# A change to a kernel

A Trainium2 kernel in raw Bass. Each change is traced through the code before it is run; then its result is given, and at the end why.

## The inputs

From the reference program:

~~~python
kernel_name = 'mk_adj_resnorm_d4_adj_r2_ca4e2f'
~~~

The reference program's inputs, by name, type and shape:

~~~text
x: float32 [1354, 256]
adj: float32 [1354, 1354]
L0_gnn_weight: float32 [256, 256]
L1_gnn_W_sa: float32 [256, 256]
L1_gnn_a_sa: float32 [1, 512]
L1_gnn_W_gcnb: float32 [256, 256]
L1_gnn_b_gcnb: float32 [256]
L1_gnn_Wa: float32 [1, 512]
L1_gnn_ba: float32 [1]
L1_gnn_Wb: float32 [1, 512]
L1_gnn_bb: float32 [1]
L2_gnn_W: float32 [256, 256]
L2_gnn_b: float32 [256]
L3_gnn_W_stack: float32 [2, 256, 512]
~~~

## The kernel

This version passes the check below. Parts that the changes do not touch are left out, as marked.

~~~python
from contextlib import ExitStack
import concourse.bass as bass
from concourse import mybir
F32 = mybir.dt.float32
BF16 = mybir.dt.bfloat16
F32R = mybir.dt.float32r
ALU = mybir.AluOpType
ACT = mybir.ActivationFunctionType
AX = mybir.AxisListType
P = 128
BANK = 512
LN_EPS = 1e-5
ATTN_EPS = 1e-5
SLOPE = 0.01
MASKED = -3.0e38
class Count:
    def __init__(self, sem):
        self.sem = sem
class Own:
    def __init__(self, eng, sem):
        self.eng, self.sem, self.n = eng, sem, 0
    def mark(self, ins):
        self.n += 1
        ins.then_inc(self.sem, 1)
        return self.n
    def link(self, ins):
        self.eng.wait_ge(self.sem, self.mark(ins))
def gnn_stack(nc, x, adj, w0, w_sa, a_sa, w_gcn, b_gcn, wa, ba, wb, bb, w2, b2, w3, out):
    N, D = x.shape
    T = -(-N // P)
    FULL = N // P
    TAIL = N - FULL * P
    NP = T * P
    KD = D // P
    assert D == 2 * P and T - FULL == 1 and w3.shape[0] == 2
    CH = [(c, min(c + BANK, N)) for c in range(0, N, BANK)]
    NC = len(CH)
    EB = BANK // P
    BANKS_T = -(-T // EB)
    RING = 4
    MASKS = 6
    PARTS = 3
    XW = [6, 7, 3, 4, 5, 6]
    QB = [(0, 1), (2, 3), (5, 0), (0, 1), (0, 1), (2, 3)]
    SB = [0, 1, 4]
    G = 2 * NC
    LEAD_S = 4
    CROSS = 2 * EB
    WB = [5, 7, 5, 7, 5, 7, 5, 7, 5, 6, 5]
    XB = [5, 2, 3]
    FIN4 = {0: 0, 4: 1, 8: 2}
    FIN5 = {0: 3, 5: 4, 10: 5}
    def kk(k):
        return P if k < FULL else TAIL
    def grp(g):
        return g * EB, min(g * EB + EB, T)
    ctx = ExitStack()
    with ctx:
        ctx.enter_context(nc.allow_non_contiguous_dma(reason="weight vectors as columns"))
        def sb(name, shape, dt=F32):
            return ctx.enter_context(nc.sbuf_tensor(name, shape, dt))
        def sem(name):
            return Count(ctx.enter_context(nc.semaphore(name)))
        adjT = sb("adjT", [P, T, NP])
        x_all = sb("x_all", [P, T, D])
        xs = sb("xs", [P, 2, D])
        vbuf = sb("vbuf", [P, 4, D])
        ident = sb("ident", [P, P])
        identb = sb("identb", [P, P], BF16)
        ones = sb("ones", [P, P])
        GATE = -(-KD * (D + 2) * 4 // 32) * 32
        old = sb("old", [P, GATE // 4 + 3 * KD * D])
        old_base = nc.sbuf_base - GATE - 12 * KD * D
        def early(name, offset, shape):
            return nc.alloc_sbuf_tensor_at(name, shape, F32, offset=old_base + offset)
        Wg = early("Wg", 0, [P, KD, D + 2])
        Wsa = early("Wsa", GATE, [P, KD, D])
        ubc = early("ubc", GATE + 4 * KD * D, [P, 2, D])
        wabc = early("wabc", GATE + 8 * KD * D, [P, 2, D])
        rm = early("rm", 0, [P, 2, BANK])
        es = early("es", 8 * BANK, [P, 2, BANK])
        W2 = sb("W2", [P, KD, D])
        W2_base = nc.sbuf_base - KD * D * 4
        W3 = sb("W3", [P, 2, KD, 2 * D])
        W3_base = nc.sbuf_base - 16 * KD * D
        ucol = sb("ucol", [P, 2, KD])
        b1b = sb("b1b", [P, D])
        b2b = sb("b2b", [P, D])
        babb = sb("babb", [P, 2])
        nsl = sb("nsl", [P, T])
        nsr = sb("nsr", [P, T])
        xdot = sb("xdot", [P, T, 2])
        attraw = sb("attraw", [P, T, 2])
        att_t = sb("att_t", [P, T, 2])
        att = sb("att", [P, T, 2])
        dg = sb("dg", [P, 4, P])
        deg = sb("deg", [P, T])
        rowdeg = sb("rowdeg", [P, T])
        rdeg = sb("rdeg", [P, T])
        brow = sb("brow", [P, T])
        dent = sb("dent", [P, T])
        coef = sb("coef", [P, T])
        nhalf = sb("nhalf", [P, 1])
        stats = sb("stats", [P, 4, 6])
        mv = sb("mv", [P, 4, 2])
        veps = sb("veps", [P, 4, 1])
        rstd = sb("rstd", [P, 4, 1])
        rden = sb("rden", [P, G, EB])
        idle = sb("idle", [P, 1])
        negmax = sb("negmax", [P, EB])
        dots = sb("dots", [P, 2, D])
        dots_base = nc.sbuf_base - 8 * D
        LONG = NP * 4
        SLOT = T * D * 4
        FEAT = -(-T * 2 * (D + 2) * 4 // 32) * 32
        at_e, at_z = 0, FEAT
        at_h, at_x, at_p = at_z + SLOT, at_z + 2 * SLOT, at_z + 3 * SLOT
        at_n = at_p + SLOT
        at_s = at_n + LONG
        at_m = at_s + LONG
        at_g = at_m + 3 * LONG
        at_w = at_g + 2 * NP * 2
        END = at_w + 2 * KD * D * 4
        sb("arena", [P, END // 4])
        base = nc.sbuf_base - END
        def at(name, offset, shape, dt=F32):
            return nc.alloc_sbuf_tensor_at(name, shape, dt, offset=base + offset)
        adj_rows = at("adj_rows", 0, [P, 3, NP])
        hi = at("hi", 3 * LONG, [P, PARTS, T, P], F32R)
        lo = at("lo", 6 * LONG, [P, PARTS, T, P], F32R)
        xw = at("xw", 9 * LONG, [P, T, D], F32R)
        pos = at("pos", 11 * LONG, [P, T, D], BF16)
        posT = at("posT", 12 * LONG, [P, KD, NP], BF16)
        KB = 2 * KD * D
        w0n = at("w0n", 13 * LONG, [P, KD, D])
        w0s = at("w0s", 13 * LONG + 2 * KB, [P, KD, D], BF16)
        w0neg = at("w0neg", 13 * LONG + 3 * KB, [P, KD, D], BF16)
        w0T = at("w0T", 13 * LONG + 4 * KB, [P, KD, D], BF16)
        a_b = at("a_b", 14 * LONG, [P, 2 * D])
        Ub = at("Ub", 14 * LONG + 8 * D, [P, 2, KD, P])
        eb = at("eb", at_e, [P, RING, NP])
        xhl = at("xhl", at_e, [P, T, 2, D], F32R)
        zT = at("zT", at_z, [P, KD, NP])
        bias2 = at("bias2", at_z, [P, T, D])
        rows2 = at("rows2", at_h, [P, 2, NP])
        hT = at("hT", at_h, [P, KD, NP])
        cT = at("cT", at_h, [P, KD, NP])
        xb = at("xb", at_x, [P, T, D])
        xp5 = at("xp5", at_p, [P, T, D])
        nslb = at("nslb", at_n, [P, NP])
        esumb = at("esumb", at_s, [P, NP])
        mask_at = [at_m + b * LONG for b in range(3)] + [at_n, at_g, at_s]
        maskT = [at(f"maskT{b}", o, [P, NP], F32R) for b, o in enumerate(mask_at)]
        signs = at("signs", at_g, [P, 2, NP], BF16)
        M3 = at("M3", at_w, [P, 2, KD, D])
        W3T = at("W3T", at_e + 3 * LONG + 8 * D, [P, 2, KD, D])
        Wh = [at("Wh0", 0, [P, T, D]), at("Wh1", at_h, [P, T, D])]
        xT = [at("xT0", SLOT, [P, KD, NP]), at("xT1", at_z, [P, KD, NP])]
        QT = at("QT", at_x, [P, KD, NP])
        ST = [at("ST0", at_p, [P, T, BANK]), at("ST1", at_m, [P, T, BANK]), at("ST2", 0, [P, T, BANK])]
        rdb = nc.alloc_sbuf_tensor_at("rdb", [P, BANK], F32, offset=dots_base)
        dgd = nc.alloc_sbuf_tensor_at("dgd", [P, EB, P], F32, offset=W2_base)
        x1a = nc.alloc_sbuf_tensor_at("x1a", [P, CROSS, D], F32, offset=W3_base)
        x1b = at("x1b", at_w, [P, T - CROSS, D])
        psum = ctx.enter_context(nc.psum_tensor("psum", [P, 8, BANK], F32))
        def bank(b, lo_=0, hi_=BANK):
            return psum[:, b, lo_:hi_]
        def bankb(b):
            return psum[:, b, :].bitcast(BF16)
# ... lines 170 to 185 left out
            def __init__(s, n):
                s.var_ready, s.rstd_ready, s.x_ready = sem(n + "_var_ready"), sem(n + "_rstd_ready"), sem(n + "_x_ready")
        NA, NB, NM = Norm("binary"), Norm("attn"), Norm("mean")
# ... lines 189 to 204 left out
        C = Ready
# ... lines 206 to 214 left out
        NG = Norm("gat")
        block = ctx.enter_context(nc.Block())
        def chunk(g):
            c0, c1 = CH[g % NC]
            return c0, c1, c1 - c0
        def buf(g):
            return ST[2] if g == G - 1 else ST[g % 2]
        def sums_of(g):
            return vbuf[:, :, :].rearrange("p (k a) n -> p k (a n)", k=KD)[:, :, 0:chunk(g)[2]]
        def x1n(i):
            return x1a[:, i, :] if i < CROSS else x1b[:, i - CROSS, :]
        def tiles(g):
            c0, c1, _ = chunk(g)
            return range(c0 // P, -(-c1 // P))
        def tiles_to(g):
            return sum(len(tiles(n)) for n in range(g))
        @block.sync
        def _(sp):
            def load_rows(i):
                if i >= 3:
                    sp.wait_ge(adjT_turned.sem, (i - 2) * BANKS_T)
                sp.dma_start(adj_rows[:, i % 3, 0:N], adj[i * P:(i + 1) * P, :]).then_inc(adj_in[i % 3].sem, 16)
            load_rows(0)
            for g in range(BANKS_T):
                t0, t1 = grp(g)
                t1 = min(t1, FULL)
                sp.dma_start(x_all[:, t0:t1, :], x[t0 * P:t1 * P, :].rearrange("(t p) d -> p t d", p=P)).then_inc(x_in[g].sem, 16)
            sp.wait_ge(pads_zero.sem, 1)
# ... lines 243 to 270 left out
        def _(pool):
# ... lines 272 to 292 left out
            def rsqrt(nm, i):
                r = kk(i)
                pool.wait_ge(nm.var_ready.sem, i + 1)
                nc.gpsimd.tensor_tensor(rstd[0:r, i % 4, :], veps[0:r, i % 4, :], nhalf[0:r, :], ALU.pow)\
                    .then_inc(nm.rstd_ready.sem, 1)
# ... lines 298 to 312 left out
            def low_half(i):
                r = kk(i)
                pool.wait_ge(xh_ready.sem, i + 1)
                nc.gpsimd.tensor_tensor(xhl[0:r, i, 1, :], x_all[0:r, i, :], xhl[0:r, i, 0, :], ALU.subtract)\
                    .then_inc(xl_ready.sem, 1)
            def add_bias2(i):
                r = kk(i)
                pool.wait_ge(b2_scaled.sem, i + 1)
                nc.gpsimd.tensor_tensor(bias2[0:r, i, :], bias2[0:r, i, :], x_all[0:r, i, :], ALU.add).then_inc(xb2_ready.sem, 1)
# ... lines 322 to 342 left out
            for j in range(T):
                add_probs(4, j)
                if j - 2 in FIN4:
                    rsqrt(NG, FIN4[j - 2])
            for j in range(T):
                add_probs(5, j)
                if j in FIN5:
                    rsqrt(NG, FIN5[j])
            for i in range(len(FIN4) + len(FIN5), T):
                rsqrt(NG, i)
        @block.scalar
        def _(act):
            own = Own(act, act_own.sem)
            act.dma_start(w0n[:, :, :], w0.rearrange("(k p) d -> p k d", p=P)).then_inc(w0_in.sem, 16)
            def adj_evac(i):
                if i >= PARTS:
                    act.wait_ge(agga_done.sem, i - PARTS + 1)
                for g in range(BANKS_T):
                    k0, k1 = grp(g)
                    act.wait_ge(adjT_turned.sem, i * BANKS_T + g + 1)
                    src = bank((i % 2) * BANKS_T + g, 0, (k1 - k0) * P).rearrange("p (k n) -> p k n", n=P)
                    nc.scalar.activation(adjT[:, k0:k1, i * P:(i + 1) * P], src, ACT.Copy)
                    nc.scalar.activation(hi[:, i % PARTS, k0:k1, :], src, ACT.Copy).then_inc(adjT_banks_read.sem, 1)
# ... lines 366 to 379 left out
            def degree(n, rows, src, dst):
                act.wait_ge(act_own.sem, own.mark(nc.scalar.activation(signs[0:rows, n % 2, 0:N], src, ACT.Sign)))
                nc.scalar.activation(signs[0:rows, n % 2, 0:N], signs[0:rows, n % 2, 0:N], ACT.Square,
                                     accum_out=dst).then_inc(deg_ready.sem, 1)
            def col_degree(j):
                r = kk(j)
                degree(j, r, adjT[0:r, j, 0:N], deg[0:r, j:j + 1])
            def row_degree(i):
                r = kk(i)
                act.wait_ge(rows2_in[i % 2].sem, 16 * (i // 2 + (2 if r < P else 1)))
                degree(i, r, rows2[0:r, i % 2, 0:N], rowdeg[0:r, i:i + 1])
            def exp_scores(j):
                r = kk(j)
                act.wait_ge(score_ready.sem, j + 1)
                nc.scalar.activation(eb[0:r, j % RING, 0:N], eb[0:r, j % RING, 0:N], ACT.Exp).then_inc(exp_ready.sem, 1)
# ... lines 395 to 430 left out
            def w3T_evac(l):
                if l == 1:
                    act.wait_ge(m3_ps.sem, 1)
                for half in range(2):
                    act.wait_ge(w3_turned.sem, 2 * l + half + 1)
                    nc.scalar.activation(W3T[:, half, :, :], bank(half).rearrange("p (k n) -> p k n", k=KD),
                                         ACT.Copy).then_inc(w3T_ready.sem, 1)
            def m3_evac(l):
                act.wait_ge(m3_ps.sem, l + 1)
                nc.scalar.activation(M3[:, l, :, :], bank(2).rearrange("p (k n) -> p k n", k=KD),
                                     ACT.Copy).then_inc(m3_ready.sem, 1)
            def gate(i):
                r = kk(i)
                act.wait_ge(gate_in.sem, i + 1)
                nc.scalar.activation(vbuf[0:r, i % 4, :], vbuf[0:r, i % 4, :], ACT.Tanh, scale=0.5).then_inc(gate_ready.sem, 1)
            def high_half(i):
                r = kk(i)
                act.wait_ge(NB.x_ready.sem, i + 1)
                nc.scalar.activation(xhl[0:r, i, 0, :], x_all[0:r, i, :], ACT.Copy).then_inc(xh_ready.sem, 1)
            def scale_b2(i):
                r = kk(i)
                if i == 0:
                    act.wait_ge(rdeg_ready.sem, 1)
                    act.wait_ge(bias_in.sem, 16 * 6)
                nc.scalar.activation(bias2[0:r, i, :], b2b[0:r, :], ACT.Copy, scale=brow[0:r, i:i + 1]).then_inc(b2_scaled.sem, 1)
# ... lines 456 to 470 left out
            def xT_evac(i):
                r = kk(i)
                act.wait_ge(c_turned.sem, i + 1)
                nc.scalar.activation(xT[0][:, :, i * P:i * P + r], bank(2 + i % 2, 0, KD * P)
                                     .rearrange("p (k n) -> p k n", k=KD)[:, :, 0:r], ACT.Copy).then_inc(C.xT_ready.sem, 1)
            def wh_evac(i):
                r = kk(i)
                act.wait_ge(wh_done.sem, i + 1)
                nc.scalar.activation(Wh[0][0:r, i, :], psum[0:r, 5, 0:D], ACT.Copy).then_inc(C.proj_ready.sem, 1)
            def q_evac(g):
                c0, c1, w = chunk(g)
                for m in range(KD):
                    act.wait_ge(q_done.sem, g * KD + m + 1)
                    nc.scalar.activation(QT[:, m, c0:c1], bank(QB[g][m], 0, w), ACT.Copy).then_inc(qT_ready.sem, 1)
            def st_copy(g, j):
                r, w = kk(j), chunk(g)[2]
                n = g * T + j
                act.wait_ge(rm_step.sem, n + 1)
                if j == 0 and g >= 2:
                    act.wait_ge(sum_done.sem, min(g - 1, NC))
                if j == 0 and g == G - 1:
                    act.wait_ge(xT1_ready.sem, NC)
                nc.scalar.activation(buf(g)[0:r, j, 0:w], psum[0:r, SB[n % 3], 0:w], ACT.Copy).then_inc(st_ready.sem, 1)
            def max_diag(g):
                act.wait_ge(negmax_ready.sem, g + 1)
                if g >= 1:
                    act.wait_ge(max_ready.sem, g)
                for n, i in enumerate(tiles(g)):
                    r = kk(i)
                    nc.scalar.activation(dg[0:r, n, :], ident[0:r, :], ACT.Copy, scale=negmax[0:r, n:n + 1]).then_inc(dgm_ready.sem, 1)
            def exp_probs(g, j):
                r, w = kk(j), chunk(g)[2]
                act.wait_ge(sub_done.sem, g * T + j + 1)
                nc.scalar.activation(buf(g)[0:r, j, 0:w], buf(g)[0:r, j, 0:w], ACT.Exp).then_inc(prob_ready.sem, 1)
            def wh1_evac(i):
                r = kk(i)
                act.wait_ge(wh1_done.sem, i + 1)
                nc.scalar.activation(Wh[1][0:r, i, :], psum[0:r, WB[i], 0:D], ACT.Copy).then_inc(wh1_ready.sem, 1)
            def den_diag(g):
                act.wait_ge(rden_ready.sem, g + 1)
                if g >= 1:
                    act.wait_ge(rden_spread.sem, g)
                for n, i in enumerate(tiles(g)):
                    r = kk(i)
                    nc.scalar.activation(dgd[0:r, n, :], ident[0:r, :], ACT.Copy, scale=rden[0:r, g, n:n + 1]).then_inc(dgd_ready.sem, 1)
            def rdb_evac(g):
                w = chunk(g)[2]
                act.wait_ge(rden_spread.sem, g + 1)
                if g >= 1:
                    act.wait_ge(gat_read.sem, g)
                nc.scalar.activation(rdb[:, 0:w], bank(6, 0, w), ACT.Copy).then_inc(rdb_ready.sem, 1)
            def x1_copy(i):
                r = kk(i)
                act.wait_ge(x1_turned.sem, i + 1)
                if i == 0:
                    act.wait_ge(wh1_done.sem, T)
                    act.wait_ge(qT_ready.sem, KD * G)
                nc.scalar.activation(x1n(i)[0:r, :], psum[0:r, XB[i % 3], 0:D], ACT.Copy).then_inc(x1n_ready.sem, 1)
            for s in range(T + 1):
                if s < T:
                    xT_evac(s)
                if s >= 1:
                    wh_evac(s - 1)
                if s == 6:
                    q_evac(0)
                if s >= 7:
                    st_copy(0, s - 7)
            for j in range(T - 6, T):
                st_copy(0, j)
            q_evac(1)
            max_diag(0)
            q_evac(2)
            def both(g, s):
                st_copy(g + 1, s)
                if s + 2 < T:
                    exp_probs(g, s + 2)
            def turnover(g, last):
                exp_probs(g + 1, 0)
                exp_probs(g + 1, 1)
                den_diag(g)
                for s in range(last):
                    both(g + 1, s)
                    if s == 1:
                        rdb_evac(g)
            exp_probs(0, 0)
            exp_probs(0, 1)
            for s in range(T):
                both(0, s)
            max_diag(1)
            turnover(0, T)
            max_diag(2)
            q_evac(3)
            turnover(1, CROSS)
            exp_probs(2, T - 1)
            q_evac(4)
            den_diag(2)
            wh1_evac(0)
            wh1_evac(1)
            rdb_evac(2)
            for i in range(2, CROSS):
                wh1_evac(i)
            for j in range(CROSS, T):
                st_copy(3, j)
            q_evac(5)
            max_diag(3)
            wh1_evac(CROSS)
            wh1_evac(CROSS + 1)
            exp_probs(3, 0)
            exp_probs(3, 1)
            for s in range(T):
                both(3, s)
                if s == 0:
                    wh1_evac(T - 1)
                else:
                    x1_copy(s - 1)
            x1_copy(T - 1)
            max_diag(4)
            exp_probs(4, 0)
            exp_probs(4, 1)
            for s in range(T):
                both(4, s)
            max_diag(5)
            for j in range(T):
                exp_probs(5, j)
        @block.vector
        def _(dve):
            own = Own(dve, dve_own.sem)
            own.link(nc.vector.memset(x_all[:, FULL, :], 0.0))
            nc.vector.memset(adj_rows[:, :, N:NP], 0.0).then_inc(pads_zero.sem, 1)
            nc.vector.memset(rdeg[:, :], 0.0)
            nc.vector.memset(attraw[:, :, :], 0.0)
            nc.vector.memset(xdot[:, :, :], 0.0)
            own.link(nc.vector.memset(Ub[:, :, :, :], 0.0))
            dve.wait_ge(w0_in.sem, 16)
            own.link(nc.vector.tensor_scalar(w0neg[:, :, :], w0n[:, :, :], 0.0, None, ALU.is_lt))
            nc.vector.scalar_tensor_tensor(out=w0s[:, :, :], in0=w0n[:, :, :], scalar=0.0, in1=w0neg[:, :, :],
                                           op0=ALU.is_gt, op1=ALU.subtract).then_inc(w0_signed.sem, 1)
            def lower_bits(i, groups=range(BANKS_T)):
                for g in groups:
                    k0, k1 = grp(g)
                    dve.wait_ge(adjT_banks_read.sem, BANKS_T * i + g + 1)
                    last = nc.vector.tensor_tensor(lo[:, i % PARTS, k0:k1, :], adjT[:, k0:k1, i * P:(i + 1) * P], hi[:, i % PARTS, k0:k1, :],
                                                   ALU.subtract)
                    if g == BANKS_T - 1:
                        last.then_inc(lo_ready.sem, 1)
            def positive(g):
                t0, t1 = grp(g)
                dve.wait_ge(x_in[g].sem, 48 if g == BANKS_T - 1 else 16)
                nc.vector.tensor_scalar(pos[:, t0:t1, :], x_all[:, t0:t1, :], 0.0, None, ALU.is_gt).then_inc(pos_ready.sem, 1)
            positive(0)
            positive(1)
            lower_bits(0)
            positive(2)
            for t0 in range(0, T, 2):
                t1 = min(t0 + 2, T)
                dve.wait_ge(xw_ps.sem, t0 // 2 + 1)
                nc.vector.tensor_copy(xw[:, t0:t1, :], bank(XW[t0 // 2], 0, (t1 - t0) * D).rearrange("p (t n) -> p t n", n=D))\
                    .then_inc(xw_ready.sem, 1)
            lower_bits(1)
            dve.wait_ge(a_in.sem, 16)
            dve.wait_ge(w_in.sem, 16 * 2)
            for half in range(2):
                for k in range(KD):
                    own.link(nc.vector.tensor_tensor_reduce(out=dots[:, 0, :], in0=Wsa[:, k, :],
                                                            in1=a_b[:, half * D:(half + 1) * D], scale=-1.0, scalar=0.0,
                                                            op0=ALU.mult, op1=ALU.add, accum_out=ucol[:, half, k:k + 1]))
            for half in range(2):
                for k in range(KD):
                    nc.vector.tensor_scalar(Ub[:, half, k, :], Ub[:, half, k, :], ucol[:, half, k:k + 1], None, ALU.add)\
                        .then_inc(ub_ready.sem, 1)
            def norm_stats(nm, i, v):
                r = kk(i)
                own.link(nc.vector.bn_stats(stats[0:r, i % 4, :], v))
                nc.vector.memset(idle[:, :], 0.0)
                own.link(nc.vector.bn_aggr(mv[0:r, i % 4, :], stats[0:r, i % 4, :]))
                nc.vector.tensor_scalar(veps[0:r, i % 4, :], mv[0:r, i % 4, 1:2], LN_EPS, None, ALU.add).then_inc(nm.var_ready.sem, 1)
            def norm_apply(nm, i, v):
                r = kk(i)
                dve.wait_ge(nm.rstd_ready.sem, i + 1)
                nc.vector.tensor_scalar(x_all[0:r, i, :], v, mv[0:r, i % 4, 0:1], rstd[0:r, i % 4, :], ALU.subtract,
                                        ALU.mult).then_inc(nm.x_ready.sem, 1)
            def finish_a(i):
                r = kk(i)
                dve.wait_ge(agga_done.sem, i + 1)
                n = own.mark(nc.vector.scalar_tensor_tensor(out=vbuf[0:r, i % 4, :], in0=psum[0:r, 6 + i % 2, 0:D], scalar=0.0,
                                                            in1=x_all[0:r, i, :], op0=ALU.max, op1=ALU.add))
                dve.wait_ge(dve_own.sem, n)
                norm_stats(NA, i, vbuf[0:r, i % 4, :])
            def dot(n, i, vec, dst):
                r = kk(i)
                if n >= 2:
                    dve.wait_ge(dots_done.sem, n - 1)
                nc.vector.tensor_tensor_reduce(out=dots[0:r, n % 2, :], in0=x_all[0:r, i, :], in1=vec[0:r, :], scale=1.0, scalar=0.0,
                                               op0=ALU.mult, op1=ALU.add, accum_out=dst[0:r, :]).then_inc(dots_done.sem, 1)
            def left_dot(i):
                dve.wait_ge(NA.x_ready.sem, i + 1)
                dot(i, i, ubc[:, 0, :], nsl[:, i:i + 1])
            for i in range(T):
                finish_a(i)
                if i == 0:
                    dve.wait_ge(ubc_ps.sem, 1)
                    nc.vector.tensor_copy(ubc[:, :, :], bank(7).rearrange("p (h n) -> p h n", h=2)).then_inc(ubc_ready.sem, 1)
                    dve.wait_ge(ubc_ready.sem, 1)
                else:
                    left_dot(i - 1)
                if i + 2 < T:
                    lower_bits(i + 2, range(0, 1))
                norm_apply(NA, i, vbuf[0:kk(i), i % 4, :])
                if i + 2 < T:
                    lower_bits(i + 2, range(1, BANKS_T))
            left_dot(T - 1)
            for i in range(T):
                dot(T + i, i, ubc[:, 1, :], nsr[:, i:i + 1])
            dve.wait_ge(dots_done.sem, 2 * T)
            def scores(j):
                r = kk(j)
                e = eb[0:r, j % RING, 0:N]
                if j >= RING:
                    dve.wait_ge(h_step.sem, j - RING + 1)
                    dve.wait_ge(den_added.sem, j - RING + 1)
                own.link(nc.vector.tensor_scalar(e, adjT[0:r, j, 0:N], 0.0, MASKED, ALU.is_equal, ALU.mult))
                if j == 0:
                    dve.wait_ge(nslb_ready.sem, NC)
                own.link(nc.vector.scalar_tensor_tensor(out=e, in0=nslb[0:r, 0:N], scalar=nsr[0:r, j:j + 1], in1=e,
                                                        op0=ALU.add, op1=ALU.add))
                nc.vector.scalar_tensor_tensor(out=e, in0=e, scalar=SLOPE, in1=e, op0=ALU.mult, op1=ALU.min)\
                    .then_inc(score_ready.sem, 1)
            def zp_evac(i):
                r = kk(i)
                dve.wait_ge(zp_done.sem, i + 1)
                nc.vector.tensor_tensor(xb[0:r, i, :], psum[0:r, 6 + i % 2, 0:D], b1b[0:r, :], ALU.add)
                nc.vector.tensor_tensor(attraw[0:r, i, :], psum[0:r, 6 + i % 2, D:D + 2], xdot[0:r, i, :], ALU.add)\
                    .then_inc(zp_read.sem, 1)
            def mean_mask(j):
                r = kk(j)
                if j >= MASKS:
                    dve.wait_ge(c_step.sem, j - MASKS + 1)
                nc.vector.tensor_scalar(maskT[j % MASKS][0:r, 0:N], adjT[0:r, j, 0:N], 0.0, None, ALU.not_equal)\
                    .then_inc(mask_ready.sem, 1)
# ... lines 710 to 751 left out
            def attn_sum(i):
                r = kk(i)
                dve.wait_ge(hp_done.sem, i + 1)
                nc.vector.scalar_tensor_tensor(out=vbuf[0:r, i % 4, :], in0=psum[0:r, 6 + i % 2, 0:D], scalar=coef[0:r, i:i + 1],
                                               in1=xb[0:r, i, :], op0=ALU.mult, op1=ALU.add).then_inc(gate_in.sem, 1)
            def attn_out(i):
                r = kk(i)
                v = vbuf[0:r, i % 4, :]
                dve.wait_ge(gate_ready.sem, i + 1)
                if i == 0:
                    dve.wait_ge(xp5_ready.sem, T)
                own.link(nc.vector.scalar_tensor_tensor(out=v, in0=v, scalar=0.5, in1=xp5[0:r, i, :], op0=ALU.mult, op1=ALU.add))
                norm_stats(NB, i, v)
# ... lines 765 to 773 left out
            def mean_out(i):
                r = kk(i)
                v = vbuf[0:r, i % 4, :]
                dve.wait_ge(xb2_ready.sem, i + 1)
                dve.wait_ge(cp_done.sem, i + 1)
                own.link(nc.vector.scalar_tensor_tensor(out=v, in0=psum[0:r, 6 + i % 2, 0:D], scalar=rdeg[0:r, i:i + 1],
                                                        in1=bias2[0:r, i, :], op0=ALU.mult, op1=ALU.add))
                norm_stats(NM, i, v)
            for i in range(T + 1):
                if i < T:
                    mean_out(i)
                if i >= 1:
                    norm_apply(NM, i - 1, vbuf[0:kk(i - 1), (i - 1) % 4, :])
            def run_max(g, j):
                r, w, n = kk(j), chunk(g)[2], g * T + j
                m, src = rm[0:r, g % 2, 0:w], psum[0:r, SB[n % 3], 0:w]
                dve.wait_ge(s_done.sem, n + 1)
                if j == 0:
                    if g >= 2:
                        dve.wait_ge(max_turned.sem, g - 1)
                    nc.vector.tensor_copy(m, src).then_inc(rm_step.sem, 1)
                else:
                    dve.wait_ge(rm_step.sem, n)
                    nc.vector.tensor_tensor(m, src, m, ALU.max).then_inc(rm_step.sem, 1)
            def max_reduce(g):
                dve.wait_ge(max_turned.sem, g + 1)
                if g >= 1:
                    dve.wait_ge(dgm_ready.sem, tiles_to(g))
                whole = [i for i in tiles(g) if kk(i) == P]
                last = nc.vector.tensor_reduce(negmax[:, 0:len(whole)], bank(6, 0, len(whole) * P).rearrange("p (t n) -> p t n", n=P),
                                               AX.X, ALU.max, negate=True)
                if len(whole) < len(tiles(g)):
                    n = len(whole)
                    last = nc.vector.tensor_reduce(negmax[0:TAIL, n:n + 1], psum[0:TAIL, 6, n * P:(n + 1) * P], AX.X, ALU.max, negate=True)
                last.then_inc(negmax_ready.sem, 1)
            def soft_step(g, j):
                c0, c1, w = chunk(g)
                if j < T:
                    r = kk(j)
                    if j == 0:
                        dve.wait_ge(max_ready.sem, g + 1)
                    dve.wait_ge(st_ready.sem, g * T + j + 1)
                    nc.vector.tensor_tensor(buf(g)[0:r, j, 0:w], buf(g)[0:r, j, 0:w], psum[0:r, 7, 0:w], ALU.add).then_inc(sub_done.sem, 1)
                if j >= 2:
                    r = kk(j - 2)
                    dve.wait_ge(es_added.sem, g * T + j - 1)
                    nc.vector.tensor_tensor(buf(g)[0:r, j - 2, 0:w], buf(g)[0:r, j - 2, 0:w], adjT[0:r, j - 2, c0:c1], ALU.mult)\
                        .then_inc(pt_ready.sem, 1)
            def rden_cols(g):
                dve.wait_ge(gat_den.sem, g + 1)
                whole = [n for n in tiles(g) if kk(n) == P]
                n = len(whole)
                last = nc.vector.reciprocal(rden[:, g, 0:n], bank(6, 0, n))
                if n < len(tiles(g)):
                    last = nc.vector.reciprocal(rden[0:TAIL, g, n:n + 1], psum[0:TAIL, 6, n:n + 1])
                last.then_inc(rden_ready.sem, 1)
            def scale_t(g):
                w = chunk(g)[2]
                t = sums_of(g)
                if g >= 1:
                    dve.wait_ge(xT1_ready.sem, g)
                dve.wait_ge(rdb_ready.sem, g + 1)
                dve.wait_ge(sum_done.sem, g + 1)
                nc.vector.tensor_tensor(t, psum[:, 2:2 + KD, 0:w], rdb[:, 0:w].unsqueeze(1).to_broadcast([P, KD, w]), ALU.mult)\
                    .then_inc(gat_read.sem, 1)
            def add_t(g):
                c0, c1, _ = chunk(g)
                dve.wait_ge(gat_read.sem, g + 1)
                nc.vector.tensor_tensor(sums_of(g), sums_of(g), xT[0][:, :, c0:c1], ALU.add).then_inc(t_ready.sem, 1)
            def leaky_t(g):
                c0, c1, _ = chunk(g)
                t = sums_of(g)
                dve.wait_ge(t_ready.sem, g + 1)
                nc.vector.scalar_tensor_tensor(out=xT[1][:, :, c0:c1], in0=t, scalar=SLOPE, in1=t, op0=ALU.mult, op1=ALU.max)\
                    .then_inc(xT1_ready.sem, 1)
            def finish_n(i):
                r, g = kk(i), NC + (i * P) // BANK
                n = i - tiles(g)[0]
                v = vbuf[0:r, i % 4, :]
                if n == 0:
                    rden_cols(g)
                    dve.wait_ge(rden_ready.sem, g + 1)
                dve.wait_ge(x1n_ready.sem, i + 1)
                dve.wait_ge(sum_done.sem, NC + i + 1)
                nc.vector.scalar_tensor_tensor(out=v, in0=psum[0:r, 2 + i % 2, 0:D], scalar=rden[0:r, g, n:n + 1],
                                               in1=x1n(i)[0:r, :], op0=ALU.mult, op1=ALU.add).then_inc(gat_read.sem, 1)
                dve.wait_ge(gat_read.sem, NC + i + 1)
                own.link(nc.vector.scalar_tensor_tensor(out=v, in0=v, scalar=SLOPE, in1=v, op0=ALU.mult, op1=ALU.max))
                own.link(nc.vector.tensor_tensor(v, v, x_all[0:r, i, :], ALU.add))
                norm_stats(NG, i, v)
            def finish_out(i):
                r = kk(i)
                if i >= 2:
                    dve.wait_ge(out_done[i % 2].sem, 16 * (i // 2))
                dve.wait_ge(NG.rstd_ready.sem, i + 1)
                nc.vector.tensor_scalar(xs[0:r, i % 2, :], vbuf[0:r, i % 4, :], mv[0:r, i % 4, 0:1], rstd[0:r, i % 4, :], ALU.subtract,
                                        ALU.mult).then_inc(out_ready.sem, 1)
            for j in range(T):
                run_max(0, j)
            max_reduce(0)
            def both(g, s):
                run_max(g + 1, s)
                soft_step(g, s + 2)
            def turnover(g, last):
                soft_step(g + 1, 0)
                soft_step(g + 1, 1)
                rden_cols(g)
                for s in range(last):
                    both(g + 1, s)
                    if s == 1:
                        scale_t(g)
                    if s == 2:
                        add_t(g)
                        leaky_t(g)
            soft_step(0, 0)
            soft_step(0, 1)
            for s in range(T):
                both(0, s)
            max_reduce(1)
            turnover(0, T)
            max_reduce(2)
            turnover(1, CROSS)
            for s in range(CROSS + 2, T + 2):
                soft_step(2, s)
            rden_cols(2)
            scale_t(2)
            add_t(2)
            leaky_t(2)
            for j in range(CROSS, T):
                run_max(3, j)
            max_reduce(3)
            soft_step(3, 0)
            soft_step(3, 1)
            for s in range(T):
                both(3, s)
            max_reduce(4)
            soft_step(4, 0)
            soft_step(4, 1)
            for s in range(T):
                both(4, s)
                if s in FIN4:
                    finish_n(FIN4[s])
                if s - 1 in FIN4:
                    finish_out(FIN4[s - 1])
            max_reduce(5)
            for s in range(T + 2):
                soft_step(5, s)
                if s in FIN5:
                    finish_n(FIN5[s])
                if s - 1 in FIN5:
                    finish_out(FIN5[s - 1])
            first = len(FIN4) + len(FIN5)
            for i in range(first, T):
                finish_n(i)
                if i > first:
                    finish_out(i - 1)
            finish_out(T - 1)
        @block.tensor
        def _(pe):
            pe.wait_ge(ident_ready.sem, 2)
            def adj_turn(i):
                if i == FULL:
                    pe.wait_ge(adj_in_tail.sem, 32)
                else:
                    pe.wait_ge(adj_in[i % 3].sem, 16 * (i // 3 + 1))
                for g in range(BANKS_T):
                    k0, k1 = grp(g)
                    if i == 1:
                        pe.wait_ge(xw_ready.sem, 3 + g)
                    if i >= 2:
                        pe.wait_ge(adjT_banks_read.sem, (i - 2) * BANKS_T + g + 1)
                    for k in range(k0, k1):
                        last = nc.tensor.transpose(bank((i % 2) * BANKS_T + g, (k - k0) * P, (k - k0 + 1) * P),
                                                   adj_rows[:, i % 3, k * P:(k + 1) * P], ident[:, :])
                    last.then_inc(adjT_turned.sem, 1)
            pe.wait_ge(pads_zero.sem, 1)
            adj_turn(0)
            pe.wait_ge(w0_signed.sem, 1)
            w0T_v = bankb(7)[:, 0:KD * D].rearrange("p (k n) -> p k n", k=KD)
            for o in range(KD):
                for k in range(KD):
                    last = nc.tensor.transpose(w0T_v[:, k, o * P:(o + 1) * P], w0s[:, o, k * P:(k + 1) * P], identb[:, :])
            last.then_inc(w0T_ps.sem, 1)
            def turn_pos(g):
                t0, t1 = grp(g)
                pe.wait_ge(pos_ready.sem, g + 1)
                for t in range(t0, t1):
                    for k in range(KD):
                        c = k * EB * P + (t - t0) * P
                        last = nc.tensor.transpose(bankb(3 + g)[:, c:c + P], pos[:, t, k * P:(k + 1) * P], identb[:, :])
                last.then_inc(pos_ps.sem, 1)
            def mul_pos(g):
                t0, t1 = grp(g)
                pe.wait_ge(posT_ready.sem, g + 1)
                if g == 0:
                    pe.wait_ge(w0T_ready.sem, 1)
                for t in range(t0, t1):
                    if t // 2 == 5:
                        pe.wait_ge(xw_ready.sem, 1)
                    for k in range(KD):
                        last = nc.tensor.matmul(bank(XW[t // 2], (t % 2) * D, (t % 2 + 1) * D), posT[:, k, t * P:(t + 1) * P],
                                                w0T[:, k, :], start=(k == 0), stop=(k == KD - 1))
                    if t % 2 or t == T - 1:
                        last.then_inc(xw_ps.sem, 1)
            turn_pos(0)
            turn_pos(1)
            mul_pos(0)
            turn_pos(2)
            mul_pos(1)
            mul_pos(2)
            adj_turn(1)
            def agg_a(i):
                r = kk(i)
                pe.wait_ge(lo_ready.sem, i + 1)
                if i == 0:
                    pe.wait_ge(xw_ready.sem, -(-T // 2))
                if i == 1:
                    pe.wait_ge(ubc_ready.sem, 1)
                if i >= 2:
                    pe.wait_ge(NA.var_ready.sem, i - 1)
                for k in range(T):
                    for part in (hi, lo):
                        last = nc.tensor.matmul(psum[0:r, 6 + i % 2, 0:D], part[0:kk(k), i % PARTS, k, 0:r], xw[0:kk(k), k, :],
                                                start=(k == 0 and part is hi), stop=(k == T - 1 and part is lo))
                last.then_inc(agga_done.sem, 1)
            for i in range(T):
                agg_a(i)
                if i == 0:
                    pe.wait_ge(ub_ready.sem, 2 * KD)
                    for half in range(2):
                        for k in range(KD):
                            last = nc.tensor.matmul(bank(7, half * D + k * P, half * D + (k + 1) * P), Ub[:, half, k, :],
                                                    ident[:, :], start=True, stop=True)
                    last.then_inc(ubc_ps.sem, 1)
                if i + 2 < T:
                    adj_turn(i + 2)
            def z_part(j):
                r = kk(j)
                pe.wait_ge(NA.x_ready.sem, j + 1)
                if j == 0:
                    pe.wait_ge(adjT_banks_read.sem, BANKS_T * T)
                for c, (c0, c1) in enumerate(CH):
                    for m in range(KD):
                        last = nc.tensor.matmul(bank(c * KD + m, 0, c1 - c0), x_all[0:r, j, m * P:(m + 1) * P],
                                                adjT[0:r, j, c0:c1], start=(j == 0), stop=(j == T - 1))
                        if j == T - 1:
                            last.then_inc(z_done.sem, 1)
            def spread_left(c):
                c0, c1 = CH[c]
                if c == 0:
                    pe.wait_ge(NA.x_ready.sem, T)
                if c == 2:
                    pe.wait_ge(nslb_ready.sem, 1)
                for i in range(c0 // P, -(-c1 // P)):
                    r = kk(i)
                    pe.wait_ge(dg_ready.sem, i + 1)
                    last = nc.tensor.matmul(bank(6 + c % 2, i * P - c0, i * P - c0 + r), ones[0:r, :], dg[0:r, i % 4, 0:r],
                                            start=True, stop=True)
                    last.then_inc(dg_used.sem, 1)
            def denominators(tiles):
                if tiles[0] == 0:
                    pe.wait_ge(zp_read.sem, T)
                    pe.wait_ge(den_added.sem, T)
                for i in tiles:
                    r = kk(i)
                    last = nc.tensor.matmul(psum[0:r, 7, i:i + 1], esumb[:, i * P:i * P + r], ones[:, 0:1], start=True, stop=True)
                if tiles[-1] == T - 1:
                    last.then_inc(den_ps.sem, 1)
            def h_part(j):
                r = kk(j)
                pe.wait_ge(exp_ready.sem, j + 1)
                for c, (c0, c1) in enumerate(CH):
                    for m in range(KD):
# ... lines 1047 to 1050 left out
                        if j == T - 1:
                            last.then_inc(h_done.sem, 1)
                            n = c * KD + m
                            denominators(range(2 * n, min(2 * n + 2, T)))
                if j < T - 1:
                    last.then_inc(h_step.sem, 1)
# ... lines 1057 to 1121 left out
            def mul_w3(l):
                pe.wait_ge(w3T_ready.sem, 2 * l + 2)
                if l == 1:
                    pe.wait_ge(m3_ready.sem, 1)
                for m in range(KD):
                    for e in range(KD):
                        last = nc.tensor.matmul(bank(2, m * D, (m + 1) * D), W3T[:, 0, e, m * P:(m + 1) * P], W3T[:, 1, e, :],
                                                start=(e == 0), stop=(e == KD - 1))
                last.then_inc(m3_ps.sem, 1)
            LEAD = 3
# ... lines 1132 to 1163 left out
            def wh_mean(i):
                r = kk(i)
                pe.wait_ge(C.xT_ready.sem, i + 1)
                if i >= 1:
                    pe.wait_ge(C.proj_ready.sem, i)
                for k in range(KD):
                    last = nc.tensor.matmul(psum[0:r, 5, 0:D], xT[0][:, k, i * P:i * P + r], W3[:, 0, k, 0:D],
                                            start=(k == 0), stop=(k == KD - 1))
                last.then_inc(wh_done.sem, 1)
            def q_mul(g):
# ... lines 1174 to 1192 left out
                for m in range(KD):
# ... lines 1194 to 1196 left out
                    last.then_inc(q_done.sem, 1)
            def s_tile(g, j):
                l, r, n = g // NC, kk(j), g * T + j
                c0, c1, w = chunk(g)
                if j == 0:
                    pe.wait_ge(qT_ready.sem, KD * (g + 1))
                if l == 0:
                    pe.wait_ge(C.xT_ready.sem, j + 1)
                else:
                    pe.wait_ge(xT1_ready.sem, (j * P) // BANK + 1)
                if n >= 3:
                    pe.wait_ge(st_ready.sem, n - 2)
                if g == 1 and j == 1:
                    pe.wait_ge(qT_ready.sem, KD * 3)
                if g == NC and j == CROSS + 1:
                    pe.wait_ge(qT_ready.sem, KD * 5)
                for k in range(KD):
                    last = nc.tensor.matmul(psum[0:r, SB[n % 3], 0:w], xT[l][:, k, j * P:j * P + r], QT[:, k, c0:c1],
                                            start=(k == 0), stop=(k == KD - 1))
                last.then_inc(s_done.sem, 1)
            def max_turn(g):
                pe.wait_ge(rm_step.sem, T * (g + 1))
                if g >= 1:
                    pe.wait_ge(negmax_ready.sem, g)
                if g == 0:
                    pe.wait_ge(NM.var_ready.sem, T)
                if g == NC + 1:
                    pe.wait_ge(wh1_ready.sem, T)
                if g >= 2:
                    pe.wait_ge(rdb_ready.sem, 1 if g == 2 else NC)
                if g == G - 1:
                    pe.wait_ge(rden_ready.sem, NC + 1)
                for n, i in enumerate(tiles(g)):
                    r = kk(i)
                    last = nc.tensor.transpose(psum[0:r, 6, n * P:(n + 1) * P], rm[:, g % 2, n * P:n * P + r], ident[:, :])
                last.then_inc(max_turned.sem, 1)
            def max_spread(g):
                if g >= 1:
                    pe.wait_ge(sub_done.sem, T * g)
                    if g == NC:
                        pe.wait_ge(wh1_ready.sem, CROSS)
                else:
                    pe.wait_ge(NM.var_ready.sem, T)
                for n, i in enumerate(tiles(g)):
                    r = kk(i)
                    pe.wait_ge(dgm_ready.sem, tiles_to(g) + n + 1)
                    last = nc.tensor.matmul(bank(7, n * P, n * P + r), ones[0:r, :], dg[0:r, n, 0:r], start=True, stop=True)
                last.then_inc(max_ready.sem, 1)
# ... lines 1245 to 1258 left out
            def den(g):
                pe.wait_ge(es_added.sem, T * (g + 1))
                pe.wait_ge(negmax_ready.sem, [2, 3, 3, 5, 6, 6][g])
                if g >= 1:
                    pe.wait_ge(rdb_ready.sem, min(g, NC))
                if g > NC:
                    pe.wait_ge(rden_ready.sem, g)
                for n, i in enumerate(tiles(g)):
                    r = kk(i)
                    last = nc.tensor.matmul(psum[0:r, 6, n:n + 1], es[:, g % 2, n * P:n * P + r], ones[:, 0:1], start=True, stop=True)
                last.then_inc(gat_den.sem, 1)
            def spread_rden(g):
                for n, i in enumerate(tiles(g)):
                    r = kk(i)
                    pe.wait_ge(dgd_ready.sem, tiles_to(g) + n + 1)
                    last = nc.tensor.matmul(bank(6, n * P, n * P + r), ones[0:r, :], dgd[0:r, n, 0:r], start=True, stop=True)
                last.then_inc(rden_spread.sem, 1)
# ... lines 1276 to 1279 left out
                    pe.wait_ge(wh1_ready.sem, i - 1)
                else:
                    pe.wait_ge(qT_ready.sem, KD * NC)
                    pe.wait_ge(sub_done.sem, NC * T)
                if WB[i] == 6:
                    pe.wait_ge(negmax_ready.sem, NC + 1)
                for k in range(KD):
                    last = nc.tensor.matmul(psum[0:r, WB[i], 0:D], xT[1][:, k, i * P:i * P + r], W3[:, 1, k, 0:D],
                                            start=(k == 0), stop=(k == KD - 1))
                last.then_inc(wh1_done.sem, 1)
            def turn_x1(i):
                r = kk(i)
                pe.wait_ge(xT1_ready.sem, NC)
                if i == 0:
                    pe.wait_ge(wh1_ready.sem, T)
                    pe.wait_ge(qT_ready.sem, KD * G)
                if i >= 3:
                    pe.wait_ge(x1n_ready.sem, i - 2)
                for k in range(KD):
                    last = nc.tensor.transpose(psum[0:r, XB[i % 3], k * P:(k + 1) * P],
                                               xT[1][:, k, i * P:i * P + r], ident[:, :])
                last.then_inc(x1_turned.sem, 1)
            def sum_n(i, j0, j1):
                r, g = kk(i), NC + (i * P) // BANK
                n = i - tiles(g)[0]
                if j0 == 0:
                    pe.wait_ge(gat_read.sem, NC + max(i - 1, 0))
                if i == 0:
                    pe.wait_ge(x1n_ready.sem, T)
                for j in range(j0, j1):
                    q = kk(j)
                    if n == 0:
                        pe.wait_ge(pt_ready.sem, g * T + j + 1)
                    last = nc.tensor.matmul(psum[0:r, 2 + i % 2, 0:D], buf(g)[0:q, j, n * P:n * P + r], Wh[1][0:q, j, :],
                                            start=(j == 0), stop=(j == T - 1))
                    if j == T - 1:
                        last.then_inc(sum_done.sem, 1)
            for i in range(4):
                c_proj(i)
            for s in range(T + 1):
                if s < T:
                    turn_mean(s)
                if s + 4 < T:
                    c_proj(s + 4)
                if s >= 1:
                    wh_mean(s - 1)
                if s == 6:
                    q_mul(0)
                if s >= 7:
                    s_tile(0, s - 7)
            for j in range(T - 6, T):
                s_tile(0, j)
            q_mul(1)
            max_turn(0)
            q_mul(2)
            s_tile(1, 0)
            max_spread(0)
            for s in range(1, LEAD_S):
                s_tile(1, s)
            for j in range(T):
                sum_t(0, j)
                if j + LEAD_S < T:
                    s_tile(1, j + LEAD_S)
                if j == T - LEAD_S:
                    max_turn(1)
                if j == T - 2:
                    max_spread(1)
            den(0)
            for s in range(LEAD_S):
                s_tile(2, s)
                if s == 1:
                    spread_rden(0)
            for j in range(T):
                sum_t(1, j)
                if j + LEAD_S < T:
                    s_tile(2, j + LEAD_S)
                if j == T - LEAD_S:
                    max_turn(2)
                if j == T - 2:
                    max_spread(2)
                    q_mul(3)
            den(1)
            for s in range(LEAD_S):
                s_tile(3, s)
                if s == 1:
                    spread_rden(1)
            for j in range(T):
                sum_t(2, j)
                if 2 <= j < CROSS - LEAD_S + 2:
                    s_tile(3, j + LEAD_S - 2)
            den(2)
            q_mul(4)
            wh1(0)
            spread_rden(2)
            for i in range(1, CROSS):
                wh1(i)
            for j in range(CROSS, T):
                s_tile(3, j)
            q_mul(5)
            max_turn(3)
            wh1(CROSS)
            wh1(CROSS + 1)
            max_spread(3)
            for j in range(T):
                s_tile(4, j)
                if j == 0:
                    wh1(T - 1)
                else:
                    turn_x1(j - 1)
            turn_x1(T - 1)
            max_turn(4)
            sum_n(0, 0, T)
            max_spread(4)
            den(3)
            for i in range(1, EB):
                for n in range(4):
                    sum_n(i, 3 * n, min(3 * n + 3, T))
                    if 4 * (i - 1) + n < T:
                        s_tile(5, 4 * (i - 1) + n)
            max_turn(5)
            sum_n(4, 0, 6)
            max_spread(5)
            sum_n(4, 6, T)
            den(4)
            for i in range(5, CROSS):
                sum_n(i, 0, T)
            den(5)
            for i in range(CROSS, T):
                sum_n(i, 0, T)
_INS = ['x', 'adj', 'L0_gnn_weight', 'L1_gnn_W_sa', 'L1_gnn_a_sa', 'L1_gnn_W_gcnb', 'L1_gnn_b_gcnb', 'L1_gnn_Wa',
        'L1_gnn_ba', 'L1_gnn_Wb', 'L1_gnn_bb', 'L2_gnn_W', 'L2_gnn_b', 'L3_gnn_W_stack']
def kernel(**inputs):
    import numpy as _np
    import concourse.bacc as _bacc
    from concourse import mybir as _mybir
    from concourse.bass_utils import run_bass_kernel_spmd as _run
    nc = _bacc.Bacc("TRN2", target_bir_lowering=False, num_devices=1)
    arrays, args = {}, []
    for name in _INS:
        a = _np.ascontiguousarray(inputs[name])
        arrays[f"in_{name}_dram"] = a
        args.append(nc.dram_tensor(f"in_{name}_dram", a.shape, _mybir.dt.from_np(a.dtype), kind="ExternalInput").ap())
    out = nc.dram_tensor("out_0_dram", inputs["x"].shape, _mybir.dt.float32, kind="ExternalOutput").ap()
    gnn_stack(nc, *args, out)
    r = _run(nc, [arrays], core_ids=[0])
    return r.results[0]["out_0_dram"]
~~~

## The check

Each version is built for the chip and then run in the instruction-level simulator with its race detector on. The run must end, and the outputs must be finite and agree with the reference within bounds. A version can fail by a data race, a semaphore race, a deadlock, NaN or inf, wrong values, a read of memory that it has not written, or a refusal by the build. The simulator fills memory that was never written with NaN and refuses most reads of bytes that still belong to an earlier tile.

## Change 1, to the kernel above

~~~diff
--- before.py
+++ after.py
@@ -48,8 +48,8 @@
     CROSS = 2 * EB
     WB = [5, 7, 5, 7, 5, 7, 5, 7, 5, 6, 5]
     XB = [5, 2, 3]
-    FIN4 = {0: 0, 4: 1, 8: 2}
-    FIN5 = {0: 3, 5: 4, 10: 5}
+    FIN4 = {1: 0, 4: 1, 8: 2}
+    FIN5 = {0: 3, 2: 4, 6: 5, 10: 6}
     def kk(k):
         return P if k < FULL else TAIL
     def grp(g):
@@ -585,11 +585,16 @@
                     x1_copy(s - 1)
             x1_copy(T - 1)
             max_diag(4)
+            st_copy(5, 0)
+            st_copy(5, 1)
             exp_probs(4, 0)
             exp_probs(4, 1)
             for s in range(T):
-                both(4, s)
-            max_diag(5)
+                if s + 2 < T:
+                    st_copy(5, s + 2)
+                    exp_probs(4, s + 2)
+                if s == T - 3:
+                    max_diag(5)
             for j in range(T):
                 exp_probs(5, j)
         @block.vector
@@ -907,15 +912,20 @@
             for s in range(T):
                 both(3, s)
             max_reduce(4)
+            run_max(5, 0)
+            run_max(5, 1)
             soft_step(4, 0)
             soft_step(4, 1)
             for s in range(T):
-                both(4, s)
+                if s + 2 < T:
+                    run_max(5, s + 2)
+                soft_step(4, s + 2)
+                if s == T - 3:
+                    max_reduce(5)
                 if s in FIN4:
                     finish_n(FIN4[s])
                 if s - 1 in FIN4:
                     finish_out(FIN4[s - 1])
-            max_reduce(5)
             for s in range(T + 2):
                 soft_step(5, s)
                 if s in FIN5:
@@ -1387,15 +1397,21 @@
                 else:
                     turn_x1(j - 1)
             turn_x1(T - 1)
+            sum_n(0, 0, 2)
             max_turn(4)
-            sum_n(0, 0, T)
+            s_tile(5, 0)
+            sum_n(0, 2, 5)
             max_spread(4)
+            s_tile(5, 1)
+            sum_n(0, 5, 8)
+            s_tile(5, 2)
+            sum_n(0, 8, T)
             den(3)
             for i in range(1, EB):
-                for n in range(4):
-                    sum_n(i, 3 * n, min(3 * n + 3, T))
-                    if 4 * (i - 1) + n < T:
-                        s_tile(5, 4 * (i - 1) + n)
+                for n in range(3):
+                    sum_n(i, 4 * n, min(4 * n + 4, T))
+                    if 3 * i + n < T:
+                        s_tile(5, 3 * i + n)
             max_turn(5)
             sum_n(4, 0, 6)
             max_spread(5)
~~~

### Trace

1. The hunks in order.
 a. `FIN4 = {1: 0, 4: 1, 8: 2}` and `FIN5 = {0: 3, 2: 4, 6: 5, 10: 6}` move `rsqrt`, `finish_n` and `finish_out`. They touch NG semaphores, `gat_read`, the i%4 slots, `xs` and PSUM banks 2 and 3.
 b. ACT: `st_copy(5,0)` and `st_copy(5,1)` go before `exp_probs(4,0)`. The rest run two ahead, and `max_diag(5)` moves to s = T-3. It touches ST[2], banks 0/1/4, `dg`, `st_ready`, `dgm_ready`.
 c. DVE: `run_max(5,·)` shifts two ahead, and `max_reduce(5)` moves inside the loop at s = T-3. It touches `rm[:,1]`, `negmax`, bank 6.
 d. PE: `sum_n(0)` is cut at 2, 5 and 8 around `max_turn(4)`, `s_tile(5,0..2)` and `max_spread(4)`. The later sums are cut by fours. It touches banks 0, 1, 2, 3, 4, 6, 7.

2. Sizes. `WB` has 11 entries, so T=11, FULL=10, NC=3, G=6, CROSS=8. The tiles of g=4 are 4..7 and those of g=5 are 8..10. KD=2.

3. Are all tiles and all norms covered once? PE issues `s_tile(5,0)`, `(5,1)`, `(5,2)`, then 3*i+n for i=1..3, n=0..2, which gives 3..10, with 11 excluded. Sums cover 0-4, 4-8, 8-11, and `sum_n(0)` covers 0-2, 2-5, 5-8, 8-11. ACT gives 0, 1, then s+2 = 2..10, and DVE likewise. `exp_probs(4)` covers 0..10. Norms: FIN4 gives 0,1,2, FIN5 gives 3..6, and `first` is 7. Pool ends with `range(7, 11)`. The final `finish_out(7)` comes at i=8, and `finish_out(6)` at s=11, inside `range(T + 2)`. Each norm is handled once and in rising order, as the counts need.

4. Hunk a on Pool. `rsqrt(NG,0)` follows `add_probs(4,3)`, 1 follows j=6, 2 follows j=10. Then 3, 4, 5, 6 follow `add_probs(5,·)` at j=0, 2, 6, 10. DVE waits in `finish_out(0)` at s=2. Does Pool get that far? `add_probs` is partly left out, but its evident input is the exp of (4,3). ACT issues that at s=1 after `st_copy(5,3)`, whose `rm_step` 59 comes from `run_max(5,3)` at DVE s=1. `soft_step(4,3)` is also at s=1. Both precede the wait. For s=9, `finish_out(2)` needs `exp_probs(4,10)`, issued at ACT s=8 before `max_diag(5)`, on `sub_done` 55 from `soft_step(4,10)` at s=8. The printed waits let it go.

5. Start of the group on four queues. PE: `sum_n(0,0,2)` waits `gat_read` 3, `x1n_ready` 11 and `pt_ready` 34, 35. `x1_copy(10)` precedes `max_diag(4)` on ACT and depends only on `turn_x1(10)`, already issued. `max_turn(4)` waits `rm_step` 55, `negmax_ready` 4, `wh1_ready` 11, `rdb_ready` 3. DVE: `max_reduce(4)`, then `run_max(5,0)` with `s_done` 56, which `s_tile(5,0)` right after `max_turn(4)` gives. `run_max(5,1)` needs `s_tile(5,1)` behind `max_spread(4)`. That needs `dgm_ready` from `max_diag(4)`, on ACT before `st_copy(5,0)`, and only `negmax_ready` 5. No cycle: `soft_step(4,0)` then has `max_ready` 5.

6. Can `s_tile(5,·)` overwrite an unread bank? n=55 uses `SB[1]` and waits `st_ready` 53, the copy of n=52, the same bank. n=57 uses `SB[0]` and waits 55, for n=54. n=58 waits 56, met by `st_copy(5,0)`; n=60 waits 58, met by `st_copy(5,2)` at ACT s=0. Each `st_copy` waits `rm_step` n+1, so the DVE read has ended before ACT reads, and PE returns after ACT. The Trainium skill's PSUM page says even two reading engines collide on a bank × quadrant, and this chain excludes that.

7. Is the split sum in bank 2 disturbed? Between its pieces PE writes banks 6, 1, 7, 1+n%3 choices out of `[0, 1, 4]`, never 2. The same PSUM page says a start clears bits only over its own bank, so the open group keeps its bits. Bank 2 was last read by `x1_copy`, covered by `x1n_ready` 11.

8. ST[2] is now written sooner. It covers arena bytes 0 to 22528, which hold `Wh0` (11264) and `xT0` (11264); `at_z` begins at 22720. `st_copy(5,0)` waits `sum_done` 3 (the last `Wh0` use by the sums) and `xT1_ready` 3 (after `add_t(2)` read `xT0`). The group-0..2 `s_tile` reads lie before the PE work already completed. Group 4 uses ST[0] and group 3 ST[1], so the reads still running in `sum_n` are elsewhere.

9. `rm[:,1]` for g=5: its last reader is `max_turn(3)`. `run_max(5,0)` waits `max_turned` 4, exactly that turn. `max_turn(4)` reads `rm[:,0]`. Each later step waits `rm_step` n before reading m, so the same-engine read-after-write is fenced.

10. Bank 6. `den(3)` waits `negmax_ready` 5, so `max_reduce(4)` has read it. DVE s=1: `run_max(5,3)`, `soft_step(4,3)`, then `finish_n(0)` calling `rden_cols(3)` on `gat_den` 4. PE reaches `den(3)` before `s_tile(5,3)`. `max_turn(5)` waits `rden_ready` 4 and `rm_step` 66. `den(4)` waits `negmax_ready` 6. Writers and readers alternate under waits.

11. Middle trips. `sum_n(2,0,4)` waits `gat_read` 4, from `finish_n(0)` at s=1. That needs tiles only to 3, while PE has already issued 3..5. `sum_n(3,0,4)` waits 5, from `finish_n(1)` at s=4, which needs `run_max(5,6)`. PE has issued 6..8 by then. `sum_done` 5 for it comes before `s_tile(5,5)`. Bank 3 is thus read before reuse.

12. DVE s=8: `run_max(5,10)` needs `s_tile(5,10)` (i=3, n=1). `max_reduce(5)` needs `max_turned` 6, after `sum_n(3,8,11)`, which has no wait beyond those met. Its `dgm_ready` is `tiles_to(5)` = 4+4+3+4+4 = 19, met by `max_diag(4)`, so `negmax` is free. Does PE need `finish_n(2)` before `max_turn(5)`? No: `gat_read` 6 is first wanted by `sum_n(4,0,6)`, afterwards, and DVE delivers it right after `max_reduce(5)`.

13. ACT `max_diag(5)` at s=8 waits `negmax_ready` 6 and `max_ready` 5, so `dg` was consumed by `max_spread(4)`. Everything ACT owes DVE before `max_reduce(5)`, namely `st_copy(5,10)` and `exp_probs(4,8)`, is issued earlier. `max_spread(5)` waits `sub_done` 55, given by `soft_step(4,10)`, so bank 7 is free. It precedes `sum_n(4,6,T)`, whose `pt_ready` 55 comes at s=10.

14. FIN5. s=0: `finish_n(3)` wants `sum_done` 7, ready. s=2: `finish_n(4)` is the first of g=4 and wants `gat_den` 5. PE issues `den(4)` straight after `sum_n(4)`, which needs `gat_read` 6 and `pt_ready` 55, both already delivered. `es_added` 55 comes from `add_probs(4,10)`. s=6: `finish_n(5)` wants `sum_done` 9, whose `sum_n(5)` needs `gat_read` 7 from `finish_n(3)`. s=10: `finish_n(6)` wants `sum_n(6)`, on `gat_read` 8. Then `finish_n(7)` needs 9, and `finish_n(8)` needs `den(5)` after `sum_n(7)`, with `rden_ready` 5 from s=2. The tail runs.

15. Slot reuse i%4: `finish_n(4)` writes slot 0 long after `finish_out(0)`, and linked ops separate them. Pool rewrites `rstd` slot 0 only on `var_ready` 5, posted behind that. `xs` keeps its `out_done` waits. For `es[:,1]`, the guard in `add_probs` is left out; `den(3)` is issued early on PE, so no printed wait is turned around.

16. Weighing: no fault was found. The riskiest new access is the early `st_copy(5,0)` into ST[2] over `Wh0` and `xT0`, closed by `act.wait_ge(sum_done.sem, min(g - 1, NC))` and `act.wait_ge(xT1_ready.sem, NC)`. Next comes `max_reduce(5)` inside the loop, closed by the acyclic order in step 12. The forecast is a pass, with remaining doubt in the unseen `add_probs` waits.

Verdict before the run: it passes the check (chance of passing: 91 in 100).

### Result

The version passed the check.

## Why change 1 passed

A near version deadlocked:

~~~text
DeadlockException: Deadlock detected!
simulate(): machine quiescent with 6 timeline(s) still parked — deadlock:
  Core 0: DVE waits for PE, PE waits for DVE.
  Core 0: DVE is stuck at I-2654 (EventSemaphore, just before kernel.py:808): max_turned (Sem194) is 5 and must be >= 6. PE I-4647 (Matmult, kernel.py:1241) would add 1, but comes 7 instructions after I-4637, where PE is stuck.
  Core 0: PE is stuck at I-4637 (EventSemaphore, just before kernel.py:1323): gat_read (Sem204) is 5 and must be >= 6. DVE I-2659 (TensorScalarPtr, kernel.py:863) would add 1, but comes 4 instructions after I-2654, where DVE is stuck; 8 more instructions would add to it.
[cut]
~~~

From that version to this one:

~~~diff
--- before.py
+++ after.py
@@ -1404,13 +1404,15 @@
             max_spread(4)
             s_tile(5, 1)
-            sum_n(0, 5, T)
+            sum_n(0, 5, 8)
+            s_tile(5, 2)
+            sum_n(0, 8, T)
             den(3)
             for i in range(1, EB):
                 for n in range(3):
                     sum_n(i, 4 * n, min(4 * n + 4, T))
-                    s_tile(5, 3 * i - 1 + n)
-            sum_n(4, 0, 2)
+                    if 3 * i + n < T:
+                        s_tile(5, 3 * i + n)
             max_turn(5)
-            sum_n(4, 2, 6)
+            sum_n(4, 0, 6)
             max_spread(5)
             sum_n(4, 6, T)
~~~

The order could most easily break where PE places `max_turn(5)`. DVE at s = T-3 = 8 runs `max_reduce(5)`, which waits for `max_turned` 6, and only afterwards `finish_n(2)`, which raises `gat_read` to 6. The first piece of `sum_n(4, …)` waits for `NC + max(i - 1, 0)` = 6, because j0 is 0. So nothing of `sum_n(4)` may stand before `max_turn(5)` on PE.

Here `max_turn(5)` comes first and `sum_n(4, 0, 6)` second. Before that turn, PE needs `gat_read` 5 at most, for `sum_n(3)`, and `finish_n(1)` gives it at s=4. The turn also needs `rm_step` 66, whose tile `s_tile(5, 10)` is issued at i=3, n=1, and `rden_ready` 4 from s=1.

The near version had `sum_n(4, 0, 2)` ahead of `max_turn(5)`. Its message shows exactly that cycle: PE stuck with `gat_read` 5 of 6, DVE stuck with `max_turned` 5 of 6, and each missing increment behind the other's wait. Its tile placement, `3 * i - 1 + n`, still covered tiles 2 to 10, so it lost no tile. The deciding rule comes from the code's waits and each engine's program order; the message confirms it.

On a chip. No chip run of this version is shown, and a pass in the simulator leaves that open.

The trace in hindsight. The forecast was right. Step 12 decided it: `gat_read` 6 is wanted only after `max_turn(5)`. Step 16 ranked that order second, behind ST[2].
False details: step 5, "and only `negmax_ready` 5": `max_diag(4)` also waits `max_ready` 4, given by `max_spread(3)`. Step 7, "1+n%3 choices": the bank is `SB[n % 3]`, so tiles 0, 1, 2 use banks 1, 4, 0. Step 13, "namely `st_copy(5,10)`": before `max_reduce(5)` the highest copy whose `st_ready` count is waited for is `st_copy(5,7)`, since `s_tile(5,10)` waits `st_ready` 63.
Steps 4, 14 and 15 lean on `add_probs`, and step 8 on `sum_t`, both left out; the pass settles those doubts for the simulator.

To carry over. When a reduction is pulled inside a loop ahead of a step that frees an accumulator, check on the producing engine that no piece of work waiting for that step's increment stands before the instruction the reduction waits for. A split sum carries its wait in its first piece, so even two terms moved early can close the cycle.
